# A change to a kernel

A Trainium2 kernel in raw Bass. Each change is traced through the code before it is run; then its result is given, and at the end why.

## The inputs

From the reference program:

~~~python
kernel_name = 'mk_gnn_resnorm_d2_gnn_r8_a79f28'
~~~

The reference program's inputs, by name, type and shape:

~~~text
x: float32 [12500, 64]
src: int32 [200000]
dst: int32 [200000]
edge_attr_16: float32 [200000, 16]
edge_attr_32: float32 [200000, 32]
L0_gnn_W_node: float32 [64, 64]
L0_gnn_W_edge: float32 [16, 4]
L0_gnn_attn_src: float32 [4, 16]
L0_gnn_attn_dst: float32 [4, 16]
L0_gnn_ln_gamma: float32 [64]
L0_gnn_ln_beta: float32 [64]
L1_gnn_W1: float32 [160, 128]
L1_gnn_b1: float32 [128]
L1_gnn_W2: float32 [128, 64]
L1_gnn_b2: float32 [64]
L1_gnn_Wn: float32 [64, 64]
L1_gnn_bn: float32 [64]
~~~

## The kernel

This version passes the check below. Parts that the changes do not touch are left out, as marked.

~~~python
from contextlib import ExitStack
import concourse.bass as bass
from concourse import mybir
F32 = mybir.dt.float32
BF16 = mybir.dt.bfloat16
I32 = mybir.dt.int32
ALU = mybir.AluOpType
ACT = mybir.ActivationFunctionType
AX = mybir.AxisListType
P = 128
N, E = 12500, 200000
D, H, HD = 64, 4, 16
F16, F32E = 16, 32
HID = 128
RECV = HID + D
SLOPE, EPS_SOFTMAX, EPS_LN = 0.2, 1e-8, 1e-5
LANE = 1568
NE = P * LANE
# ... lines 19 to 24 stand in the diff
ROW = D + 2 * H
ZCOL, MCOL = D, D + H
# ... lines 27 to 37 left out
def build(nc, x, xT2, src, dst, e16g, e32g, W_node, W_nodeT, W_edge, attn_src, attn_dst, gamma, beta,
          W1, b1, W2, b2, Wn, bn, out):
    table0 = nc.dram_tensor("table0", (NP, ROW), F32).ap()
    dst_term = nc.dram_tensor("dst_term", (NE, H), F32).ap()
    rows0 = nc.dram_tensor("rows0", (NE, ROW), F32).ap()
# ... lines 43 to 45 left out
    rows1 = nc.dram_tensor("rows1", (NE, HID), F32).ap()
    table0_q = table0.rearrange("(q b) c -> q b c", b=NB)
# ... lines 48 to 54 left out
    x_q = x.rearrange("(q b) c -> q b c", b=NB)
    out_q = out.rearrange("(q b) c -> q b c", b=NB)
    with ExitStack() as ctx:
        ctx.enter_context(nc.allow_non_contiguous_dma(reason="one column of the small tables: a few elements"))
        def sb(name, shape, dt=F32):
            return ctx.enter_context(nc.sbuf_tensor(name, shape, dt))
        def sem(name):
            return ctx.enter_context(nc.semaphore(name))
        ps = ctx.enter_context(nc.psum_tensor("ps", [P, 8, 512], F32))
        src_idx = sb("src_idx", [P, LANE], I32)
        same = sb("same", [P, LANE])
        node_wide = sb("node_wide", [P, NB * D])
        iota_q = sb("iota_q", [P, NC, P])
        below = sb("below", [P, NC, P])
        carry_sel = sb("carry_sel", [P, NC, P])
        zeros = sb("zeros", [P, ZERO_COLS])
        ident = sb("ident", [P, P])
        ones = sb("ones", [P, P])
# ... lines 73 to 76 left out
        acat = sb("acat", [D, 2 * H])
        wnT2 = sb("wnT2", [D, 2 * D])
# ... lines 79 to 87 stand in the diff
        lane_of = sb("lane_of", [P, NB])
        upto = sb("upto", [P, NB + 1])
        degree = sb("degree", [P, NB])
        has = sb("has", [P, NB])
        inv_deg = sb("inv_deg", [P, NB])
        tmp_nb = sb("tmp_nb", [P, NB])
# ... lines 94 to 100 stand in the diff
        lows = sb("lows", [P, NK + 2])
        eps = sb("eps", [P, 1])
        scrap = sb("scrap", [P, 64])
        carry0 = sb("carry0", [P, ROW])
        carry1 = sb("carry1", [P, D])
        lane_rows = sb("lane_rows", [P, ROW])
        ix = [sb(f"ix{s}", [P, C0], I32) for s in range(4)]
        end_ix = [sb(f"end_ix{r}", [P, NC], I32) for r in range(2)]
# ... lines 109 to 111 left out
        def part(arena, at, *shape):
            size = 1
            for s in shape:
                size *= s
            flat = arena[:, at:at + size]
            if len(shape) == 1:
                return flat
            if len(shape) == 2:
                return flat.rearrange("p (a b) -> p a b", b=shape[1])
            return flat.rearrange("p (a b c) -> p a b c", b=shape[1], c=shape[2])
        G0 = [part(edge_arena, s * C0 * ROW, C0, ROW) for s in range(RING0)]
        R0 = [part(edge_arena, (RING0 + r) * C0 * ROW, C0, ROW) for r in range(2)]
        W1R = C1 * HID
        G1 = [part(edge_arena, s * W1R, C1, HID) for s in range(RING1)]
        X1 = [part(edge_arena, (RING1 + s) * W1R, C1, HID) for s in range(RING1)]
        H1 = [part(edge_arena, (2 * RING1 + s) * W1R, C1, HID) for s in range(RING1)]
# ... lines 128 to 134 stand in the diff
        dst_lo = part(node_arena, LANE + LW // 2, LW // 2).bitcast(BF16)
        split_i = part(node_arena, LANE + LW, LANE).bitcast(I32)
        junk_v = part(node_arena, 2 * LANE + LW, LANE // 2).bitcast(BF16)
        junk_a = part(node_arena, 2 * LANE + LW + LANE // 2, LANE // 2).bitcast(BF16)
# ... lines 139 to 142 left out
        tab0 = [part(node_arena, at + r * 6 * ROW, 6, ROW) for r in range(2)]
        RG0 = [part(node_arena, r * NC * ROW, NC, ROW) for r in range(2)]
        xc = [part(node_arena, 1440 + r * NC * D, NC, D) for r in range(2)]
        hc = [part(node_arena, 2720 + r * NC * ROW, NC, ROW) for r in range(2)]
# ... lines 147 to 153 stand in the diff
        e8 = part(node_arena, 11536, NC, 2 * H)
        cc = part(node_arena, 11736, NC, ROW)
        z1 = part(node_arena, 11616, NC, H)
        z2 = part(node_arena, 11656, NC, H)
        mu = part(node_arena, 11696, NC)
        var = part(node_arena, 11706, NC)
        rstd = part(node_arena, 11716, NC)
        big_a = part(node_arena, 4160, H, P)
        big_b = part(node_arena, 4672, H, P)
# ... lines 163 to 170 stand in the diff
        fused_mm, fused_in = sem("fused_mm"), sem("fused_in")
        tab_mm, tab_out, tab_stored = sem("tab_mm"), sem("tab_out"), sem("tab_stored")
# ... lines 173 to 177 left out
        upto_ready, nodes_ready = sem("upto_ready"), sem("nodes_ready")
        dv = sem("dv")
# ... lines 180 to 191 left out
        end_ix_ready, rg0_in = sem("end_ix_ready"), [sem("rg0_in0"), sem("rg0_in1")]
        xh_in, node0_used = [sem("xh_in0"), sem("xh_in1")], sem("node0_used")
        sel_ready, carried, x_used = sem("sel_ready"), sem("carried"), sem("carried_used")
# ... lines 195 to 201 stand in the diff
        pss_stored, pds_stored, pds_scattered = [sem("pss_st0"), sem("pss_st1")], [sem("pds_st0"), sem("pds_st1")], [sem("pds_sc0"), sem("pds_sc1")]
        lane_recv_in = sem("lane_recv_in")
# ... lines 204 to 209 left out
        dv1, rows1_ready, recv_used = sem("dv1"), sem("rows1_ready"), sem("recv_used")
        rows1_stored = [sem(f"rows1_stored{s}") for s in range(RING1)]
# ... lines 212 to 221 stand in the diff
        def _(sp):
            sp.wait_ge(cleared, 1)
            small = [(wnT2[:, 0:D], W_nodeT), (wnT2[:, D:2 * D], W_nodeT),
                     (w0[0:D, 0:D], W_node), (w0[D:2 * D, ROW:ROW + D], W_node)]
            small += [(acat[HD * h:HD * h + HD, h:h + 1], attn_src[h, :].rearrange("(d a) -> d a", a=1)) for h in range(H)]
# ... lines 227 to 233 left out
            sp.dma_start(node_wide[:, :], xT2).then_inc(xT_in, 16)
# ... lines 235 to 242 left out
            for g, m in enumerate(TABG):
                sp.wait_ge(tab_out, g + 1)
                sp.dma_start(table0_q[:, 6 * g:6 * g + 2 * m, :], tab0[g % 2][:, 0:2 * m, :]).then_inc(tab_st[g % 2], 16)
            later = [(w1e_bd[F32E * j:F32E * j + F32E, HID * j:HID * j + HID], W1[2 * D:2 * D + F32E, :]) for j in range(G1E)]
# ... lines 247 to 254 stand in the diff
            for c in range(2):
                sp.dma_start(edge_terms[c][:, :, :], e16g[:, 4 * c:4 * c + 4, :]).then_inc(e16_in[c], 16)
# ... lines 257 to 259 left out
            sp.dma_start(node_wide[:, 0:LANE * H], dst_term_p).then_inc(terms_in, 16)
            def chunk0(c, slot, it):
# ... lines 262 to 266 left out
                if not (isinstance(c, int) and c + 2 >= K0):
                    sp.dma_start(edge_terms[par][:, :, :], e16g[:, bass.ds(c * 4 + 8, 4), :]).then_inc(e16_in[par], 16)
                sp.wait_ge(rows0_ready, c + 2)
                sp.dma_start(rows0_p[:, bass.ds(c * C0, C0), :], R0[par]).then_inc(rows0_stored[par], 16)
# ... lines 271 to 275 left out
            for par in range(2):
                sp.wait_ge(rows0_stored[par], 16 * (1 + K0 // 2 + (1 - par)))
# ... lines 278 to 297 stand in the diff
                sp.wait_ge(pds_scattered[r], 16 * (NB // 2 + 1))
# ... lines 299 to 302 left out
            def chunk1(c, s, loads):
                if loads:
                    sp.wait_ge(edge1_mm, c + 1)
                    sp.dma_start(edge_terms[s][:, 0:2, :], e32g[:, bass.ds(c * 2 + 2 * RING1, 2), :]).then_inc(e32_in[s], 16)
                    sp.wait_ge(recv_used, c + 2)
                    sp.dma_start(X1[s], recv_p[:, bass.ds(c * C1 + RING1 * C1, C1), :]).then_inc(recv_in[s], 16)
                sp.wait_ge(rows1_ready, c + 2)
                sp.dma_start(rows1_p[:, bass.ds(c * C1, C1), :], H1[s]).then_inc(rows1_stored[s], 16)
# ... lines 311 to 329 left out
        def _(pool):
# ... lines 331 to 374 left out
            with pool.Fori(0, (K0 - 1) // RING0 - 1) as it:
                for slot in range(RING0):
                    pool.wait_ge(nodes_ready, 1)
                    pool.wait_ge(ix0_ready, gather_turn)
                    pool.wait_ge(rows0_ready, free_turn)
                    pool.reg_add(gather_turn, gather_turn, 1)
                    pool.reg_add(free_turn, free_turn, 1)
                    gather0(slot)
# ... lines 383 to 389 stand in the diff
            def scatter_first(r):
                for b in range(NC):
                    pool.indirect_dma_start(recv_term, bass.IndirectOffsetOnAxis(ap=start_ix[r][:, b:b + 1], axis=0),
                                            PDs[r][:, b, :], None, bounds_check=NE - 1, oob_is_err=False).then_inc(pds_scattered[r], 16)
            for par in range(2):
# ... lines 395 to 418 stand in the diff
            def gather1(slot):
# ... lines 420 to 422 left out
            for r in range(2):
                pool.wait_ge(pss_stored[r], 16 * (NK // 2 + 1))
                pool.wait_ge(pds_stored[r], 16 * (NK // 2 + 1))
# ... lines 426 to 432 left out
            with pool.Fori(0, K1 // RING1 - 1) as it:
                for slot in range(RING1):
                    pool.wait_ge(nodes_ready, 1)
                    pool.wait_ge(ix1_ready, gather_turn)
                    pool.wait_ge(relu_done, free_turn)
                    pool.reg_add(gather_turn, gather_turn, 1)
                    pool.reg_add(free_turn, free_turn, 1)
                    gather1(slot)
            for s in range(RING1):
# ... lines 442 to 455 stand in the diff
                return pe.matmul(out_, lhsT, rhs, start=start, stop=stop)
            pe.wait_ge(weights_in, 16 * WEIGHT_DMAS_0)
            mm(ps[:, 7, 0:2 * H], wnT2[:, :], acat[:, :]).then_inc(fused_mm, 1)
            pe.wait_ge(xT_in, 16)
            pe.wait_ge(fused_in, 1)
            for g, m in enumerate(TABG):
                if g >= 4:
                    pe.wait_ge(tab_out, g - 3)
                for j in range(m):
                    pair = 3 * g + j
                    last = mm(ps[:, g % 4, j * 2 * ROW:(j + 1) * 2 * ROW], node_wide[:, pair * P:pair * P + P], w0[:, :])
                last.then_inc(tab_mm, 1)
            pe.wait_ge(seg_mm, 1)
            mm(ps[:, 7, 128:256], ones[:, :], below[:, 0, :]).then_inc(fused_mm, 1)
# ... lines 470 to 485 left out
            def scores(c, par, it2):
                pe.wait_ge(e16_in[par], it2 * 16 + 16)
                pe.wait_ge(edge_mm_free, c + 1)
                for g in range(4):
                    last = mm(ps[:, par, 32 * g:32 * g + 32], edge_terms[par][:, g, :], we_bd[:, :])
# ... lines 491 to 495 left out
            for step in range(2):
                pe.wait_ge(carry_ready, step + 1)
                for h in range(H):
                    if step == 0:
                        last = mm(ps[:, 2, h * P:h * P + P], ones[:, :], big_a[:, h, :])
                    else:
                        last = pe.transpose(ps[:, 3, h * P:h * P + P], big_c[:, h, :], ident[:, :])
                last.then_inc(carry_mm, 1)
            pe.wait_ge(carry_ready, 3)
            tail = R0[0][:, C0 - 1, :]
            for h in range(H):
                mm(ps[:, 4, h * HD:h * HD + HD], big_b[:, h, :], tail[:, h * HD:h * HD + HD])
# ... lines 508 to 537 stand in the diff
                pe.wait_ge(e32_in[s], it * 16 + 16)
                pe.wait_ge(pre_ready, c + 1)
                for g in range(2):
                    last = mm(ps[:, 2 * s + g, :], edge_terms[s][:, g, :], w1e_bd[:, :])
                last.then_inc(edge1_mm, 1)
            with pe.Fori(0, K1 // RING1) as it:
                for s in range(RING1):
                    edge1(it * RING1 + s, s, it)
            pe.wait_ge(rows1_ready, K1 + 1)
# ... lines 547 to 564 stand in the diff
                    node1(it * 2 + r, r, it)
        @block.scalar
        def _(act):
            def ix_copy(slot, cols, width, ready):
                act.activation(ix[slot][:, 0:width], src_idx[:, cols], ACT.Copy).then_inc(ready, 1)
            act.sem_inc(row_free[1], 1)
            act.sem_inc(pss_out, 2)
            act.sem_inc(cc_ready, 1)
# ... lines 573 to 577 left out
            with act.Fori(0, NB // 2) as j:
# ... lines 579 to 581 left out
                act.activation(lane_of[:, bass.ds(j * 2 + 1, 1)], row[:, LANE:LANE + 1], ACT.Copy).then_inc(row_free[1], 1)
# ... lines 583 to 592 left out
            for slot in range(RING1):
# ... lines 594 to 627 stand in the diff
                act.activation(H1[s], G1[s], ACT.Relu).then_inc(relu_done, 1)
                if copies:
                    ix_copy(s, bass.ds(c * C1 + RING1 * C1, C1), C1, ix1_ready)
            with act.Fori(0, K1 // RING1 - 1) as it:
                for s in range(RING1):
# ... lines 633 to 645 stand in the diff
            def link(ins):
                done[0] += 1
                ins.then_inc(dv, 1)
                dve.wait_ge(dv, done[0])
            tt, ts, stt, scan = dve.tensor_tensor, dve.tensor_scalar, dve.scalar_tensor_tensor, dve.tensor_tensor_scan
            dve.sem_inc(row_free[0], 1)
            dve.sem_inc(edge_mm_free, 2)
            dve.sem_inc(pds_out, 2)
# ... lines 654 to 659 stand in the diff
            dve.tensor_copy(w0[0:D, D:ROW], ps[0:D, 7, 0:2 * H])
            dve.tensor_copy(w0[D:2 * D, ROW + D:2 * ROW], ps[D:2 * D, 7, 0:2 * H]).then_inc(fused_in, 1)
            for g, m in enumerate(TABG):
# ... lines 663 to 665 left out
                bank = ps[:, g % 4, 0:2 * m * ROW].rearrange("p (b c) -> p b c", c=ROW)
                dve.tensor_copy(a_dst[:, 6 * g:6 * g + 2 * m, :], bank[:, :, MCOL:ROW])
                dve.tensor_copy(tab0[g % 2][:, 0:2 * m, :], bank).then_inc(tab_out, 1)
# ... lines 669 to 672 left out
            link(dve.tensor_copy(ends_i[:, 3:4], dst_i[:, LANE - 1:LANE]))
# ... lines 674 to 680 stand in the diff
            link(ts(split_i, dst_i, 0xFF00, None, ALU.bitwise_and))
            dve.tensor_copy(dst_hi[:, 0:LANE], split_i)
            link(ts(node_half[:, :], node_id[:, :], 0.5, None, ALU.add))
            def lanes_hot(k, r):
                link(ts(below[:, :, :], iota_q[:, :, :], lows[:, k], None, ALU.is_ge))
                stt(onehot[r], iota_q[:, :, :], nexts[:, k], below[:, :, :], ALU.is_lt, ALU.mult).then_inc(onehot_ready, 1)
# ... lines 687 to 741 left out
            def wide(ap, shape):
                return ap.to_broadcast(shape)
            def turn0(c, slot, it):
# ... lines 745 to 772 left out
                for h in range(H):
                    last = scan(R[:, :, ZCOL + h], wq[:, :, H + h], wq[:, :, h], before[:, ZCOL + h:ZCOL + h + 1], ALU.mult, ALU.add)
# ... lines 775 to 781 left out
            for h in range(H):
                last = ts(big_a[:, h, :], ident[:, :], tail[:, MCOL + h:MCOL + h + 1], None, ALU.mult)
            last.then_inc(carry_ready, 1)
# ... lines 785 to 788 left out
            tt(big_b, big_a, wide(mc.unsqueeze(2), [P, H, P]), ALU.subtract).then_inc(carry_exp, 1)
            dve.wait_ge(carry_exp, 2)
            tt(big_c, big_c, seg4, ALU.mult).then_inc(carry_ready, 1)
            dve.wait_ge(carry_mm, 2)
            dve.tensor_copy(big_b.rearrange("p h l -> p (h l)"), ps[:, 3, :]).then_inc(carry_ready, 1)
            dve.wait_ge(carry_mm, 3)
# ... lines 795 to 809 stand in the diff
            def chained(sem_, start, steps):
                n = [0]
                def chain(ins):
                    n[0] += 1
                    ins.then_inc(sem_, 1)
                    dve.wait_ge(sem_, start + n[0])
# ... lines 816 to 834 stand in the diff
                chain(dve.reciprocal(z1, z1))
                chain(tt(z1, z1, wide(has[:, bass.ds(k * NC, NC)].unsqueeze(2), [P, NC, H]), ALU.mult))
                for i in range(2):
                    last = tt(e8[:, :, H * i:H * i + H], f8[:, :, H * i:H * i + H], z1, ALU.mult)
# ... lines 839 to 873 stand in the diff
            HOLDS, STEPS1 = C1, 2 * C1 - 1
            def turn1(c, s, it, start, first=False, final=False):
# ... lines 876 to 908 left out
                for g in range(2):
                    part_g = G1[s][:, G1E * g:G1E * g + G1E, :].rearrange("p t f -> p (t f)")
                    last = tt(part_g, part_g, ps[:, 2 * s + g, :], ALU.add)
                last.then_inc(pre_ready, 1)
# ... lines 913 to 920 left out
            dve.wait_ge(rg0_in[0], 16 * NB // 2)
            dve.wait_ge(rg0_in[1], 16 * NB // 2)
            dve.tensor_copy(end_ix[0][:, :], end_idx[:, 0:NC])
# ... lines 924 to 954 stand in the diff
    from concourse.bass_utils import run_bass_kernel_spmd
    a = {k: np.ascontiguousarray(v) for k, v in inputs.items()}
    xp = np.concatenate([a["x"], np.zeros((NP - N, D), a["x"].dtype)])
# ... lines 958 to 980 left out
~~~

## The check

Each version is built for the chip and then run in the instruction-level simulator with its race detector on. The run must end, and the outputs must be finite and agree with the reference within bounds. A version can fail by a data race, a semaphore race, a deadlock, NaN or inf, wrong values, a read of memory that it has not written, or a refusal by the build. The simulator fills memory that was never written with NaN and refuses most reads of bytes that still belong to an earlier tile. The race detector takes semaphore waits and drains, with what follows from them, as order. Queue order serves between TensorE's matmuls and transposes, except in the row-tile case below; on another engine it does not order a compute instruction's write after an earlier compute instruction's read, whatever the distance. It also counts as data races, when nothing orders them, two engines on one PSUM bank and 32-partition quadrant, reads included; two matmuls from different row tiles of one tiling mode into one bank and quadrant; and two Pool instructions in which different Q7 cores both read or both write the same 16 partitions, the cores being counted from each operand's start partition. A wait on an engine's compute instruction covers its earlier compute instructions. Most reads of SBUF or PSUM bytes last written under another tensor's name are refused, padding included.

## Change 1, to the kernel above

~~~diff
--- before.py
+++ after.py
@@ -19,6 +19,7 @@
 NB = 100
 NP = P * NB
 NC = 10
+QUADS = [(0, 4), (4, 8), (8, NC)]
 NPC = NC // 2
 NK = NB // NC
 REAL_Q = N // NB
@@ -79,9 +80,9 @@
         we_bd = sb("we_bd", [P, G0E * H])
         w1e_bd = sb("w1e_bd", [P, G1E * HID])
         w1n = sb("w1n", [P, 2, 2 * HID + D])
+        bias_row = sb("bias_row", [1, RECV])
         w2 = sb("w2", [HID, D])
-        b1_bc = sb("b1_bc", [P, HID])
-        row_bc = sb("row_bc", [P, 4, D])
+        row_bc = sb("row_bc", [P, 3, D])
         a_dst = sb("a_dst", [P, NB, H])
         node_id = sb("node_id", [P, NB])
         node_half = sb("node_half", [P, NB])
@@ -94,7 +95,7 @@
         start_idx = sb("start_idx", [P, NB], I32)
         end_idx = sb("end_idx", [P, NB + 2 * NC], I32)
         ends_i = sb("ends_i", [P, 4], I32)
-        ends = sb("ends", [P, 5])
+        ends = sb("ends", [P, 6])
         k10 = sb("k10", [P, NK + 2])
         firsts = sb("firsts", [P, NK + 2])
         nexts = sb("nexts", [P, NK + 2])
@@ -128,7 +129,7 @@
         score = sb("score", [P, C0, H])
         expo = sb("expo", [P, C0, 2 * H])
         wq = sb("wq", [P, C0, 2 * H])
-        node_arena = sb("node_arena", [P, 12800])
+        node_arena = sb("node_arena", [P, 13120])
         dst_i = part(node_arena, 0, LANE).bitcast(I32)
         LW = LANE + 2
         dst_hi = part(node_arena, LANE, LW // 2).bitcast(BF16)
@@ -147,7 +148,7 @@
         PSs = [part(node_arena, 4160 + r * NC * HID, NC, HID) for r in range(2)]
         PDs = [part(node_arena, 6720 + r * NC * HID, NC, HID) for r in range(2)]
         ya = part(node_arena, 9280, NC, D)
-        yb = part(node_arena, 9920, NC, D)
+        x1c = [part(node_arena, (9920, 12456)[r], NC, D) for r in range(2)]
         sq = part(node_arena, 10560, NC, D)
         x1T = [part(node_arena, 11200 + j * P, P) for j in range(2)]
         f8 = part(node_arena, 11456, NC, 2 * H)
@@ -163,8 +164,10 @@
         big_c = part(node_arena, 5184, H, P)
         mc = part(node_arena, 5696, H)
         RG1 = [part(node_arena, r * NC * HID, NC, HID) for r in range(2)]
-        rgT = [part(node_arena, 2560 + j * P, P) for j in range(2)]
-        fin = [part(node_arena, 2816 + r * NC * D, NC, D) for r in range(2)]
+        rgT = [part(node_arena, 6560 + j * 4 * P, 4 * P) for j in range(len(QUADS))]
+        b2_part = part(node_arena, 0, NB, D)
+        fin = [part(node_arena, 2560 + r * NC * D, NC, D) for r in range(2)]
+        PAIRS = NB // 2
         weights_in, weights1_in = sem("weights_in"), sem("weights1_in")
         xT_in, dst_in, nexts_in, src_in, wraps_in = sem("xT_in"), sem("dst_in"), sem("nexts_in"), sem("src_in"), sem("wraps_in")
         cleared, consts = sem("cleared"), sem("consts")
@@ -195,7 +198,7 @@
         cc_ready, cc_free = sem("cc_ready"), sem("cc_free")
         dvn = sem("dvn")
         e8_ready, f8_ready = sem("e8_ready"), sem("f8_ready")
-        dev_ready, sq_ready, var_ready, std_ready = sem("dev_ready"), sem("sq_ready"), sem("var_ready"), sem("std_ready")
+        own_term, var_ready, std_ready = sem("own_term"), sem("var_ready"), sem("std_ready")
         x1_ready, x1T_mm, x1T_ready, send_mm, recv_mm = sem("x1_ready"), sem("x1T_mm"), sem("x1T_ready"), sem("send_mm"), sem("recv_mm")
         pss_out, pds_out = sem("pss_out"), sem("pds_out")
         start_ix_ready = sem("start_ix_ready")
@@ -212,10 +215,9 @@
         carry1_mm, carry1_cp = sem("carry1_mm"), sem("carry1_cp")
         rg1_in, rg1_used, end1_ix_ready = [sem("rg1_in0"), sem("rg1_in1")], sem("rg1_used"), sem("end1_ix_ready")
         sel1_ready, rgT_mm, rgT_ready, agg_mm, agg_used = sem("sel1_ready"), sem("rgT_mm"), sem("rgT_ready"), sem("agg_mm"), sem("agg_used")
-        dvf, dev1_ready, sq1_ready, var1_ready, std1_ready, fin_ready = sem("dvf"), sem("dev1_ready"), sem("sq1_ready"), sem("var1_ready"), sem("std1_ready"), sem("fin_ready")
+        dvf, var1_ready, std1_ready, fin_ready = sem("dvf"), sem("var1_ready"), sem("std1_ready"), sem("fin_ready")
         fin_stored = [sem("fin_stored0"), sem("fin_stored1")]
         block = ctx.enter_context(nc.Block())
-        PAIRS = NB // 2
         TABG = [min(3, PAIRS - 3 * g) for g in range((PAIRS + 2) // 3)]
         COLS = [(c, min(512, LANE + 1 - c)) for c in range(0, LANE + 1, 512)]
         @block.sync
@@ -247,8 +249,8 @@
             for j in range(2):
                 later += [(w1n[D * j:D * j + D, j, 0:HID], W1[0:D, :]), (w1n[D * j:D * j + D, j, HID:2 * HID], W1[D:2 * D, :]),
                           (w1n[D * j:D * j + D, j, 2 * HID:2 * HID + D], Wn)]
-            later += [(w2[:, :], W2), (b1_bc[:, :], b1.partition_broadcast(P))]
-            later += [(row_bc[:, i, :], v.partition_broadcast(P)) for i, v in enumerate((gamma, beta, b2, bn))]
+            later += [(w2[:, :], W2), (bias_row[:, 0:HID], b1.unsqueeze(0)), (bias_row[:, HID:RECV], bn.unsqueeze(0))]
+            later += [(row_bc[:, i, :], v.partition_broadcast(P)) for i, v in enumerate((gamma, beta, b2))]
             for a, b in later:
                 sp.dma_start(a, b).then_inc(weights1_in, 16)
             assert len(later) == WEIGHT_DMAS_1
@@ -278,20 +280,23 @@
             for r in range(2):
                 sp.dma_start(xc[r], x_q[:, r * NC:r * NC + NC, :]).then_inc(xh_in[r], 16)
                 sp.dma_start(hc[r], table0_q[:, r * NC:r * NC + NC, :]).then_inc(xh_in[r], 16)
-            def node0(k, r, loads):
+            def tables(k, r):
                 sp.wait_ge(pss_out, k * NPC + (NPC + 2))
                 sp.dma_start(table1s_q[:, bass.ds(k * NC, NC), :], PSs[r]).then_inc(pss_stored[r], 16)
                 sp.wait_ge(pds_out, k * NPC + (NPC + 2))
                 sp.dma_start(table1d_q[:, bass.ds(k * NC, NC), :], PDs[r]).then_inc(pds_stored[r], 16)
-                if loads:
-                    sp.wait_ge(node0_used, k + 1)
-                    sp.dma_start(xc[r], x_q[:, bass.ds(k * NC + 2 * NC, NC), :]).then_inc(xh_in[r], 16)
-                    sp.dma_start(hc[r], table0_q[:, bass.ds(k * NC + 2 * NC, NC), :]).then_inc(xh_in[r], 16)
-            with sp.Fori(0, NK // 2 - 1) as it:
-                for r in range(2):
-                    node0(it * 2 + r, r, True)
-            for k in (NK - 2, NK - 1):
-                node0(k, k % 2, False)
+            def node_rows(k, r):
+                sp.wait_ge(node0_used, k + 1)
+                sp.dma_start(xc[r], x_q[:, bass.ds(k * NC + 2 * NC, NC), :]).then_inc(xh_in[r], 16)
+                sp.dma_start(hc[r], table0_q[:, bass.ds(k * NC + 2 * NC, NC), :]).then_inc(xh_in[r], 16)
+            node_rows(0, 0)
+            with sp.Fori(0, NK // 2 - 2) as it:
+                for r in range(2):
+                    node_rows(it * 2 + (r + 1), 1 - r)
+                    tables(it * 2 + r, r)
+            node_rows(NK - 3, 1)
+            for k in range(NK - 4, NK):
+                tables(k, k % 2)
             for s in range(RING1):
                 sp.dma_start(edge_terms[s][:, 0:2, :], e32g[:, 2 * s:2 * s + 2, :]).then_inc(e32_in[s], 16)
             for r in range(2):
@@ -383,7 +388,7 @@
             pool.wait_ge(ix0_ready, K0)
             pool.wait_ge(rows0_ready, K0 - 3)
             gather0(0)
-            def gather_last(k, r, rows, RG, done):
+            def gather_last(r, rows, RG, done):
                 for b in range(NC):
                     pool.indirect_dma_start(RG[r][:, b, :], None, rows,
                                             bass.IndirectOffsetOnAxis(ap=end_ix[r][:, b:b + 1], axis=0)).then_inc(done[r], 16)
@@ -395,24 +400,28 @@
                 pool.wait_ge(rows0_stored[par], 16 * (1 + K0 // 2 + (1 - par)))
             for r in range(2):
                 pool.wait_ge(end_ix_ready, r + 1)
-                gather_last(r, r, rows0, RG0, rg0_in)
+                gather_last(r, rows0, RG0, rg0_in)
             pool.wait_ge(recv_zeroed, 32 * K0)
+            pool.wait_ge(end_ix_ready, 3)
+            gather_last(0, rows0, RG0, rg0_in)
             pool.reg_mov(gather_turn, 1)
-            pool.reg_mov(free_turn, 3)
+            pool.reg_mov(free_turn, 4)
             pool.reg_mov(out_turn, NPC + 2)
-            with pool.Fori(0, NK // 2 - 1) as it:
-                for r in range(2):
+            with pool.Fori(0, NK // 2 - 2) as it:
+                for r in range(2):
+                    pool.wait_ge(nodes_ready, 1)
+                    pool.wait_ge(end_ix_ready, free_turn)
+                    pool.reg_add(free_turn, free_turn, 1)
+                    gather_last(1 - r, rows0, RG0, rg0_in)
                     pool.wait_ge(nodes_ready, 1)
                     pool.wait_ge(pds_out, out_turn)
                     pool.wait_ge(start_ix_ready, gather_turn)
                     pool.reg_add(out_turn, out_turn, NPC)
                     pool.reg_add(gather_turn, gather_turn, 1)
                     scatter_first(r)
-                    pool.wait_ge(nodes_ready, 1)
-                    pool.wait_ge(end_ix_ready, free_turn)
-                    pool.reg_add(free_turn, free_turn, 1)
-                    gather_last(0, r, rows0, RG0, rg0_in)
-            for k in (NK - 2, NK - 1):
+            pool.wait_ge(end_ix_ready, NK)
+            gather_last(1, rows0, RG0, rg0_in)
+            for k in range(NK - 4, NK):
                 pool.wait_ge(pds_out, k * NPC + NPC + 2)
                 pool.wait_ge(start_ix_ready, k + 1)
                 scatter_first(k % 2)
@@ -442,14 +451,14 @@
                 pool.wait_ge(rows1_stored[s], 16 * (K1 // RING1 + 1))
             for r in range(2):
                 pool.wait_ge(end1_ix_ready, r + 1)
-                gather_last(r, r, rows1, RG1, rg1_in)
+                gather_last(r, rows1, RG1, rg1_in)
             pool.reg_mov(gather_turn, 3)
             with pool.Fori(0, NK // 2 - 1) as it:
                 for r in range(2):
                     pool.wait_ge(nodes_ready, 1)
                     pool.wait_ge(end1_ix_ready, gather_turn)
                     pool.reg_add(gather_turn, gather_turn, 1)
-                    gather_last(0, r, rows1, RG1, rg1_in)
+                    gather_last(r, rows1, RG1, rg1_in)
         @block.tensor
         def _(pe):
             def mm(out_, lhsT, rhs, start=True, stop=True):
@@ -508,30 +517,44 @@
                 last = mm(ps[:, 4, ZCOL + h:ZCOL + h + 1], big_b[:, h, :], tail[:, ZCOL + h:ZCOL + h + 1])
             last.then_inc(carry_mm, 1)
             pe.wait_ge(carry_ready, 4)
-            def node0(k, r, it):
+            def carry(k):
                 pe.wait_ge(sel_ready, k + 1)
                 pe.wait_ge(cc_ready, k + 1)
                 for b in range(NC):
                     last = mm(ps[:, b // 5, (b % 5) * ROW:(b % 5 + 1) * ROW], carry_sel[:, b, :], carry0[:, :])
                 last.then_inc(carried, 1)
+            def project(k, r, next_carry):
+                def turned(g):
+                    pe.transpose(ps[:, 2 + (r + g) % 2, 0:P], x1c[r][:, 2 * g:2 * g + 2, :].rearrange("p a b -> p (a b)"),
+                                 ident[:, :]).then_inc(x1T_mm, 1)
                 pe.wait_ge(x1_ready, k + 1)
-                for g in range(NC // 2):
+                turned(0)
+                for g in range(NPC):
                     turn = (r + g) % 2
-                    pe.transpose(ps[:, 2 + turn, 0:P], yb[:, 2 * g:2 * g + 2, :].rearrange("p a b -> p (a b)"),
-                                 ident[:, :]).then_inc(x1T_mm, 1)
-                    pe.wait_ge(x1T_ready, k * (NC // 2) + (g + 1))
+                    if g + 1 < NPC:
+                        turned(g + 1)
+                    pe.wait_ge(x1T_ready, k * NPC + (g + 1))
                     pe.wait_ge(pss_out, k * NPC + (g + 1))
                     for j in range(2):
                         last = mm(ps[:, 4 + turn, j * HID:(j + 1) * HID], x1T[turn], w1n[:, j, 0:HID])
                     last.then_inc(send_mm, 1)
                     pe.wait_ge(pds_out, k * NPC + (g + 1))
                     for j in range(2):
-                        last = mm(ps[:, 6 + turn, j * RECV:(j + 1) * RECV], x1T[turn], w1n[:, j, HID:HID + RECV])
+                        o = ps[:, 6 + turn, j * RECV:(j + 1) * RECV]
+                        mm(o, x1T[turn], w1n[:, j, HID:HID + RECV], True, False)
+                        last = mm(o, ones[0:1, :], bias_row[:, :], False, True)
                     last.then_inc(recv_mm, 1)
+                    if g == 2 and next_carry:
+                        carry(k + 2)
             pe.wait_ge(weights1_in, 16 * WEIGHT_DMAS_1)
-            with pe.Fori(0, NK // 2) as it:
-                for r in range(2):
-                    node0(it * 2 + r, r, it)
+            pe.wait_ge(own_term, 1)
+            carry(0)
+            carry(1)
+            with pe.Fori(0, NK // 2 - 1) as it:
+                for r in range(2):
+                    project(it * 2 + r, r, True)
+            for k in (NK - 2, NK - 1):
+                project(k, k % 2, False)
             pe.wait_ge(pss_out, NB // 2 + 2)
             pe.wait_ge(pds_out, NB // 2 + 2)
             def edge1(c, s, it):
@@ -547,18 +570,23 @@
             pe.wait_ge(pre_ready, K1 + RING1)
             mm(ps[:, 0, 0:P], H1[(K1 - 1) % RING1][:, C1 - 1, :], same_segT[:, :]).then_inc(carry1_mm, 1)
             pe.wait_ge(carry1_cp, 1)
-            mm(ps[:, 1, 0:D], rgT[0], w2[:, :]).then_inc(carry1_mm, 1)
+            mm(ps[:, 1, 0:D], rgT[0][:, 0:P], w2[:, :]).then_inc(carry1_mm, 1)
             pe.wait_ge(carry1_cp, 2)
             def node1(k, r, it):
+                pe.wait_ge(rg1_in[r], it * (16 * NC) + 16 * NC)
+                pe.wait_ge(rgT_ready, k * len(QUADS) + len(QUADS))
+                for n, (lo, hi) in enumerate(QUADS):
+                    for b in range(lo, hi):
+                        last = pe.transpose(ps[:, 4 + n, (b - lo) * P:(b - lo + 1) * P], RG1[r][:, b, :], ident[:, :])
+                    last.then_inc(rgT_mm, 1)
                 pe.wait_ge(sel1_ready, k + 1)
-                pe.wait_ge(rg1_in[r], it * (16 * NC) + 16 * NC)
                 pe.wait_ge(agg_used, k + 1)
-                for b in range(NC):
-                    pe.transpose(ps[:, 4 + b % 2, 0:P], RG1[r][:, b, :], ident[:, :]).then_inc(rgT_mm, 1)
-                    pe.wait_ge(rgT_ready, k * NC + (b + 1))
-                    o = ps[:, 2 * r + b // 5, (b % 5) * D:(b % 5 + 1) * D]
-                    mm(o, rgT[b % 2], w2[:, :], True, False)
-                    last = mm(o, carry_sel[:, b, :], carry1[:, :], False, True)
+                for n, (lo, hi) in enumerate(QUADS):
+                    pe.wait_ge(rgT_ready, k * len(QUADS) + (n + 1 + len(QUADS)))
+                    for b in range(lo, hi):
+                        o = ps[:, 2 * r + b // 5, (b % 5) * D:(b % 5 + 1) * D]
+                        mm(o, rgT[n][:, (b - lo) * P:(b - lo + 1) * P], w2[:, :], True, False)
+                        last = mm(o, carry_sel[:, b, :], carry1[:, :], False, True)
                 last.then_inc(agg_mm, 1)
             with pe.Fori(0, NK // 2) as it:
                 for r in range(2):
@@ -594,34 +622,55 @@
                 ix_copy(slot, slice(slot * C1, slot * C1 + C1), C1, ix1_ready)
             act.wait_ge(carry_exp, 1)
             act.activation(big_c, big_b, ACT.Exp).then_inc(carry_exp, 1)
-            def node0(k, r, it):
+            def root(turn, variance, std):
+                act.wait_ge(variance, turn + 1)
+                act.activation(rstd, var, ACT.Sqrt, bias=eps[:, 0:1], scale=1.0 / D).then_inc(std, 1)
+            def carries_out(k):
                 act.wait_ge(carried, k + 1)
                 act.wait_ge(cc_free, k + 1)
                 act.activation(cc.rearrange("p (a b) c -> p a (b c)", a=2), ps[:, 0:2, 0:5 * ROW], ACT.Copy).then_inc(cc_ready, 1)
+            def project(k, r, pairs):
+                for g in pairs:
+                    turn = (r + g) % 2
+                    pair = slice(2 * g, 2 * g + 2)
+                    act.wait_ge(x1T_mm, k * NPC + (g + 1 + NPC))
+                    act.activation(x1T[turn], ps[:, 2 + turn, 0:P], ACT.Copy).then_inc(x1T_ready, 1)
+                    act.wait_ge(send_mm, k * NPC + (g + 1))
+                    act.activation(PSs[r][:, pair, :].rearrange("p b f -> p (b f)"), ps[:, 4 + turn, 0:2 * HID],
+                                   ACT.Copy).then_inc(pss_out, 1)
+                    bank = ps[:, 6 + turn, 0:2 * RECV].rearrange("p (b f) -> p b f", f=RECV)
+                    act.wait_ge(recv_mm, k * NPC + (g + 1))
+                    act.activation(PDs[r][:, pair, :], bank[:, :, 0:HID], ACT.Copy)
+                    act.activation(node_wide[:, bass.ds(k * (NC * D) + 2 * g * D, 2 * D)].rearrange("p (b f) -> p b f", f=D),
+                                   bank[:, :, HID:RECV], ACT.Copy).then_inc(pds_out, 1)
+            def slots(k, r, it):
+                act.wait_ge(pss_stored[r], it * 16 + 16)
+                act.wait_ge(pds_stored[r], it * 16 + 16)
+                act.wait_ge(pds_scattered[r], it * (16 * NC) + 16)
+                act.reg_add(spare, spare, 1)
+                act.activation(start_ix[r][:, :], start_idx[:, bass.ds(k * NC, NC)], ACT.Copy).then_inc(start_ix_ready, 1)
+            def turn(k, r, it, last=False):
                 act.wait_ge(e8_ready, k + 1)
                 act.activation(f8, e8, ACT.Exp).then_inc(f8_ready, 1)
-                for n in range(2):
-                    norm(k * 2 + n, dev_ready, sq_ready, var_ready, std_ready)
-                act.wait_ge(pss_stored[r], it * 16 + 16)
-                act.wait_ge(x1_ready, k + 1)
-                act.reg_add(spare, spare, 1)
-                for g in range(NC // 2):
-                    turn = (r + g) % 2
-                    act.wait_ge(x1T_mm, k * (NC // 2) + (g + 1))
-                    act.activation(x1T[turn], ps[:, 2 + turn, 0:P], ACT.Copy).then_inc(x1T_ready, 1)
-                    act.wait_ge(send_mm, k * NPC + (g + 1))
-                    act.activation(PSs[r][:, 2 * g:2 * g + 2, :].rearrange("p b f -> p (b f)"), ps[:, 4 + turn, 0:2 * HID],
-                                   ACT.Copy).then_inc(pss_out, 1)
-            def norm(turn, dev, squares, variance, std):
-                act.wait_ge(dev, turn + 1)
-                act.activation(sq, ya, ACT.Square).then_inc(squares, 1)
-                act.wait_ge(variance, turn + 1)
-                act.activation(rstd, var, ACT.Sqrt, bias=eps[:, 0:1], scale=1.0 / D).then_inc(std, 1)
+                if r is not None:
+                    slots(k - 1, r, it)
+                    project(k - 1, r, (0, 1, 2))
+                root(k * 2, var_ready, std_ready)
+                if not last:
+                    carries_out(k + 1)
+                if r is not None:
+                    project(k - 1, r, (3, 4))
+                root(k * 2 + 1, var_ready, std_ready)
             spare = act.alloc_register("spare")
             act.reg_mov(spare, 0)
-            with act.Fori(0, NK // 2) as it:
-                for r in range(2):
-                    node0(it * 2 + r, r, it)
+            carries_out(0)
+            turn(0, None, None)
+            with act.Fori(0, NK // 2 - 1) as it:
+                for r in range(2):
+                    turn(it * 2 + (r + 1), r, it)
+            turn(NK - 1, 0, NK // 2 - 1, last=True)
+            slots(NK - 1, 1, NK // 2 - 1)
+            project(NK - 1, 1, range(NPC))
             def turn1(c, s, it, copies):
                 act.wait_ge(rows1_stored[s], it * 16 + 16)
                 act.wait_ge(pre_ready, c + (1 + RING1))
@@ -633,13 +682,20 @@
                     turn1(it * RING1 + s, s, it, True)
             for c in range(K1 - RING1, K1):
                 turn1(c, c % RING1, c // RING1, False)
-            def node1(k):
-                for b in range(NC):
-                    act.wait_ge(rgT_mm, k * NC + (b + 1))
-                    act.activation(rgT[b % 2], ps[:, 4 + b % 2, 0:P], ACT.Copy).then_inc(rgT_ready, 1)
-                norm(k, dev1_ready, sq1_ready, var1_ready, std1_ready)
-            with act.Fori(0, NK) as k:
-                node1(k)
+            def turned(k, r):
+                for n, (lo, hi) in enumerate(QUADS):
+                    act.wait_ge(rgT_mm, k * len(QUADS) + (n + 1))
+                    act.activation(rgT[n][:, 0:(hi - lo) * P], ps[:, 4 + n, 0:(hi - lo) * P], ACT.Copy).then_inc(rgT_ready, 1)
+                act.activation(end_ix[r][:, :], end_idx[:, bass.ds(k * NC + 2 * NC, NC)], ACT.Copy).then_inc(end1_ix_ready, 1)
+            act.wait_ge(carry1_cp, 2)
+            turned(0, 0)
+            with act.Fori(0, NK // 2 - 1) as it:
+                for r in range(2):
+                    turned(it * 2 + (r + 1), 1 - r)
+                    root(it * 2 + r, var1_ready, std1_ready)
+            turned(NK - 1, 1)
+            root(NK - 2, var1_ready, std1_ready)
+            root(NK - 1, var1_ready, std1_ready)
         @block.vector
         def _(dve):
             done = [0]
@@ -654,6 +710,8 @@
             dve.sem_inc(cc_free, 1)
             dve.sem_inc(pre_ready, RING1)
             dve.sem_inc(agg_used, 2)
+            dve.sem_inc(x1T_mm, NPC)
+            dve.sem_inc(rgT_ready, len(QUADS))
             dve.memset(end_idx[:, NB:NB + 2 * NC], 0)
             dve.memset(R0[1][:, C0 - 1, :], 0.0).then_inc(rows0_ready, 1)
             dve.wait_ge(fused_mm, 1)
@@ -674,7 +732,9 @@
             dve.tensor_copy(ends[:, 0:4], ends_i[:, :])
             link(dve.tensor_copy(ends[:, 4:5], ends_i[:, 0:1]))
             link(dve.memset(ends[0:1, 4:5], -1.0))
-            for table, col in ((firsts, 0), (nexts, 1), (lows, 4)):
+            link(tt(ends[:, 5:6], ends[:, 0:1], ends[:, 1:2], ALU.is_equal))
+            link(stt(ends[:, 5:6], ends[:, 5:6], float(4 * NP), ends[:, 0:1], ALU.mult, ALU.add))
+            for table, col in ((firsts, 5), (nexts, 1), (lows, 4)):
                 ts(table[:, :], k10[:, :], ends[:, col:col + 1], -1.0, ALU.subtract, ALU.mult)
             link(ts(split_i, dst_i, 0xFF, None, ALU.bitwise_and))
             link(dve.tensor_copy(dst_lo[:, 0:LANE], split_i))
@@ -795,15 +855,13 @@
             dve.tensor_copy(carry0[:, 0:MCOL], ps[:, 4, 0:MCOL])
             dve.tensor_copy(carry0[:, MCOL:ROW], mc).then_inc(carry_ready, 1)
             dve.sem_inc(end_ix_ready, 2)
-            def choose(k, chain, ready):
-                chain(ts(below[:, :, :], iota_q[:, :, :], nexts[:, bass.ds(k, 1)], None, ALU.is_lt))
-                stt(carry_sel[:, :, :], iota_q[:, :, :], firsts[:, bass.ds(k, 1)], below[:, :, :],
-                    ALU.is_equal, ALU.mult).then_inc(ready, 1)
-            def norm(chain, turn, dev, squares, variance, std):
+            def choose(k, ready):
+                ts(carry_sel[:, :, :], iota_q[:, :, :], firsts[:, bass.ds(k, 1)], None, ALU.is_equal).then_inc(ready, 1)
+            def norm(chain, turn, variance, std):
                 chain(dve.tensor_reduce(mu, ya, AX.X, ALU.add))
                 chain(ts(mu, mu, 1.0 / D, None, ALU.mult))
-                tt(ya, ya, wide(mu.unsqueeze(2), [P, NC, D]), ALU.subtract).then_inc(dev, 1)
-                dve.wait_ge(squares, turn + 1)
+                chain(tt(ya, ya, wide(mu.unsqueeze(2), [P, NC, D]), ALU.subtract))
+                chain(tt(sq, ya, ya, ALU.mult))
                 dve.tensor_reduce(var, sq, AX.X, ALU.add).then_inc(variance, 1)
                 dve.wait_ge(std, turn + 1)
                 chain(dve.reciprocal(rstd, rstd))
@@ -816,19 +874,21 @@
                 def end():
                     assert n[0] == steps, n[0]
                 return chain, end
-            STEPS0 = 23
-            def node0(k, r, it):
+            STEPS0 = 24
+            def node0(k, r, it, first=False, more=True):
                 chain, end = chained(dvn, k * STEPS0, STEPS0)
-                choose(k, chain, sel_ready)
+                RG, x1 = RG0[r], x1c[r]
+                if more:
+                    dve.wait_ge(carried, k + 1)
+                    choose(k + 1, sel_ready)
                 dve.wait_ge(rg0_in[r], it * (16 * NC) + 16 * NC)
                 dve.wait_ge(cc_ready, k + 2)
                 dve.wait_ge(xh_in[r], it * 32 + 32)
-                RG = RG0[r]
                 chain(tt(z1, RG[:, :, MCOL:ROW], cc[:, :, MCOL:ROW], ALU.max))
                 tt(e8[:, :, 0:H], RG[:, :, MCOL:ROW], z1, ALU.subtract)
                 tt(e8[:, :, H:2 * H], cc[:, :, MCOL:ROW], z1, ALU.subtract).then_inc(e8_ready, 1)
                 dve.wait_ge(f8_ready, k + 1)
-                chain(tt(z1, RG[:, :, ZCOL:MCOL], f8[:, :, 0:H], ALU.mult))
+                tt(z1, RG[:, :, ZCOL:MCOL], f8[:, :, 0:H], ALU.mult)
                 chain(tt(z2, cc[:, :, ZCOL:MCOL], f8[:, :, H:2 * H], ALU.mult))
                 chain(tt(z1, z1, z2, ALU.add))
                 chain(ts(z1, z1, EPS_SOFTMAX, None, ALU.add))
@@ -839,35 +899,38 @@
                 chain(last)
                 heads = lambda a: a.rearrange("p b (h d) -> p b h d", d=HD)
                 tt(heads(ya), heads(RG[:, :, 0:D]), wide(e8[:, :, 0:H].unsqueeze(3), [P, NC, H, HD]), ALU.mult)
-                chain(tt(heads(yb), heads(cc[:, :, 0:D]), wide(e8[:, :, H:2 * H].unsqueeze(3), [P, NC, H, HD]), ALU.mult))
+                chain(tt(heads(sq), heads(cc[:, :, 0:D]), wide(e8[:, :, H:2 * H].unsqueeze(3), [P, NC, H, HD]), ALU.mult))
                 dve.sem_inc(cc_free, 1)
                 ts(end_ix[r][:, :], end_idx[:, bass.ds(k * NC + 2 * NC, NC)], 1.0, None, ALU.mult).then_inc(end_ix_ready, 1)
-                chain(tt(ya, ya, yb, ALU.add))
+                chain(tt(ya, ya, sq, ALU.add))
                 chain(tt(ya, ya, hc[r][:, :, 0:D], ALU.add))
-                norm(chain, k * 2, dev_ready, sq_ready, var_ready, std_ready)
+                norm(chain, k * 2, var_ready, std_ready)
                 chain(tt(ya, ya, wide(rstd.unsqueeze(2), [P, NC, D]), ALU.mult))
                 chain(tt(ya, ya, wide(row_bc[:, 0:1, :], [P, NC, D]), ALU.mult))
                 chain(tt(ya, ya, wide(row_bc[:, 1:2, :], [P, NC, D]), ALU.add))
                 chain(tt(ya, ya, xc[r], ALU.add))
                 dve.sem_inc(node0_used, 1)
-                norm(chain, k * 2 + 1, dev_ready, sq_ready, var_ready, std_ready)
-                chain(tt(yb, ya, wide(rstd.unsqueeze(2), [P, NC, D]), ALU.mult))
-                dve.sem_inc(x1_ready, 1)
-                dve.wait_ge(pds_scattered[r], it * (16 * NC) + 16)
-                dve.wait_ge(pds_stored[r], it * 16 + 16)
-                ts(start_ix[r][:, :], start_idx[:, bass.ds(k * NC, NC)], 1.0, None, ALU.mult).then_inc(start_ix_ready, 1)
-                for g in range(NPC):
-                    bank = ps[:, 6 + (r + g) % 2, 0:2 * RECV].rearrange("p (b f) -> p b f", f=RECV)
-                    pair = slice(2 * g, 2 * g + 2)
-                    dve.wait_ge(recv_mm, k * NPC + (g + 1))
-                    tt(PDs[r][:, pair, :], bank[:, :, 0:HID], wide(b1_bc[:, :].unsqueeze(1), [P, 2, HID]), ALU.add)
-                    tt(node_wide[:, bass.ds(k * (NC * D) + 2 * g * D, 2 * D)].rearrange("p (b f) -> p b f", f=D),
-                       bank[:, :, HID:RECV], yb[:, pair, :], ALU.add).then_inc(pds_out, 1)
+                norm(chain, k * 2 + 1, var_ready, std_ready)
+                if not first:
+                    dve.wait_ge(x1T_mm, k * NPC)
+                tt(x1, ya, wide(rstd.unsqueeze(2), [P, NC, D]), ALU.mult).then_inc(x1_ready, 1)
                 end()
             dve.wait_ge(weights1_in, 16 * WEIGHT_DMAS_1)
-            with dve.Fori(0, NK // 2) as it:
-                for r in range(2):
-                    node0(it * 2 + r, r, it)
+            for j in range(2):
+                own = w1n[D * j:D * j + D, j, 2 * HID:2 * HID + D]
+                last = tt(own, own, ident[D * j:D * j + D, D * j:D * j + D], ALU.add)
+            last.then_inc(own_term, 1)
+            choose(0, sel_ready)
+            node0(0, 0, 0, first=True)
+            with dve.Fori(0, NK // 2 - 1) as it:
+                for r in range(2):
+                    node0(it * 2 + (r + 1), 1 - r, it + r)
+            node0(NK - 1, 1, NK // 2 - 1, more=False)
+            dve.wait_ge(pds_out, NB // 2 + 2)
+            dve.wait_ge(pss_stored[0], 16 * (NK // 2 + 1))
+            own = node_wide[:, :].rearrange("p (b d) -> p b d", d=D)
+            link(tt(b2_part, wide(has[:, :].unsqueeze(2), [P, NB, D]), wide(row_bc[:, 2:3, :], [P, NB, D]), ALU.mult))
+            link(tt(own, own, b2_part, ALU.add))
             link(dve.memset(H1[RING1 - 1][:, C1 - 1, :], 0.0))
             dve.sem_inc(rows1_ready, 1)
             dve.wait_ge(lane_recv_in, 16)
@@ -924,31 +987,30 @@
             link(dve.tensor_copy(end_ix[1][:, :], end_idx[:, NC:2 * NC]))
             dve.sem_inc(end1_ix_ready, 2)
             dve.wait_ge(carry1_mm, 1)
-            dve.tensor_copy(rgT[0], ps[:, 0, 0:P]).then_inc(carry1_cp, 1)
+            dve.tensor_copy(rgT[0][:, 0:P], ps[:, 0, 0:P]).then_inc(carry1_cp, 1)
             dve.wait_ge(carry1_mm, 2)
             dve.tensor_copy(carry1[:, :], ps[:, 1, 0:D]).then_inc(carry1_cp, 1)
-            STEPS2 = 8
-            def node1(k, r, it):
+            STEPS2 = 7
+            def node1(k, r, it, more=True):
                 chain, end = chained(dvf, k * STEPS2, STEPS2)
-                choose(k, chain, sel1_ready)
                 five = lambda a: a.rearrange("p (a b) d -> p a b d", b=5)
-                per_node = lambda a: a[:, bass.ds(k * NC, NC)]
                 dve.wait_ge(agg_mm, k + 1)
-                ts(end_ix[r][:, :], end_idx[:, bass.ds(k * NC + 2 * NC, NC)], 1.0, None, ALU.mult).then_inc(end1_ix_ready, 1)
-                tt(sq, wide(per_node(has).unsqueeze(2), [P, NC, D]), wide(row_bc[:, 2:3, :], [P, NC, D]), ALU.mult)
+                if more:
+                    choose(k + 1, sel1_ready)
                 chain(tt(five(ya), ps[:, 2 * r:2 * r + 2, 0:5 * D].rearrange("p a (b d) -> p a b d", d=D),
-                         wide(per_node(inv_deg).rearrange("p (a b) -> p a b", b=5).unsqueeze(3), [P, 2, 5, D]), ALU.mult))
+                         wide(inv_deg[:, bass.ds(k * NC, NC)].rearrange("p (a b) -> p a b", b=5).unsqueeze(3), [P, 2, 5, D]), ALU.mult))
                 dve.sem_inc(agg_used, 1)
-                chain(tt(ya, ya, sq, ALU.add))
                 chain(tt(ya, ya, node_wide[:, bass.ds(k * (NC * D), NC * D)].rearrange("p (b d) -> p b d", d=D), ALU.add))
-                chain(tt(ya, ya, wide(row_bc[:, 3:4, :], [P, NC, D]), ALU.add))
-                norm(chain, k, dev1_ready, sq1_ready, var1_ready, std1_ready)
+                norm(chain, k, var1_ready, std1_ready)
                 dve.wait_ge(fin_stored[r], it * 16 + 16)
                 tt(fin[r], ya, wide(rstd.unsqueeze(2), [P, NC, D]), ALU.mult).then_inc(fin_ready, 1)
                 end()
-            with dve.Fori(0, NK // 2) as it:
+            choose(0, sel1_ready)
+            with dve.Fori(0, NK // 2 - 1) as it:
                 for r in range(2):
                     node1(it * 2 + r, r, it)
+            node1(NK - 2, 0, NK // 2 - 1)
+            node1(NK - 1, 1, NK // 2 - 1, more=False)
 def kernel(**inputs):
     import numpy as np
     import concourse.bacc as bacc
~~~

### Trace

1. Hunks in order.
 - QUADS splits 10 blocks into 4, 4, 2.
 - bias_row [1,192] is new, b1_bc goes, row_bc has 3 rows, and `ends` has 6 columns.
 - node_arena grows to 13120 columns; x1c, rgT, b2_part and fin are laid out in it.
 - own_term replaces the dev/sq semaphores.
 - The bias DMAs change. SP splits into tables and node_rows, and Pool gathers one block ahead.
 - PE gets carry and project, with a K=1 bias matmul in banks 6 and 7; node1 transposes into banks 4 to 6.
 - ScalarE takes over start_ix, PDs and node_wide.
 - VectorE gets sentinel firsts, a shorter choose, a new norm, STEPS0=24, a b2 pass and STEPS2=7.

2. Builder counts. `later` loses one b1 entry and one of four row_bc entries, and gains two bias_row entries: 1+1+4=6 becomes 1+2+3=6, so WEIGHT_DMAS_1 still holds.
 - norm now chains reduce, scale, subtract, square and reciprocal, which is 5.
 - node0 chains: max, z2, add, eps, reciprocal, has, last, heads(sq), two adds = 10; norm = 15; four = 19; norm = 24. This equals STEPS0.
 - node1: 2+5=7, equal to STEPS2.

3. Space. The arena adds 1280 bytes, bias_row 768 and ends 8; b1_bc returns 512 and row_bc 256. The net growth is about 1.3 KiB per partition, and the total cannot be formed from the printed lines.

4. Sentinel. Does dropping `below` from choose change values? The old product was iota==first and iota<next. `ends[:,5]` adds 4*NP to first when first equals next, which pushes it outside the iota range. If the ends are sorted, first<next otherwise, and the product is unchanged. Each of the two new steps is linked.

5. Carry pipeline, first trips. carry(0) needs sel_ready 1 from `choose(0, sel_ready)` and cc_ready 1 from ScalarE's initial increment. It gives carried 1. node0(0) then runs choose(1), and carries_out(0) lifts cc_ready to 2, so carry(1) proceeds.
 - In turn(0), carries_out(1) needs carried 2 and cc_free 2; the latter comes after node0(0) has read cc. It lifts cc_ready to 3, which node0(1) awaits.
 - Middle: project(3) issues carry(5) after g=2. That needs sel_ready 6 from the start of node0(4) and cc_ready 6 from carries_out(4), which turn(4) runs after project(3,(0,1,2)). PE had already issued what those three need, so there is no cycle.
 - Last: carry(9) comes from project(7), and node0(9) skips choose.

6. x1c reuse. node0(k) waits `x1T_mm, k * NPC`. With 5 preloaded, k=2 waits for 10, which is all five transposes of block 0. For k=9 it waits for 45, meaning blocks 0 to 7. x1c[1] spans 12456..13096, after cc ends at 12456, and stays inside 13120.

7. Transpose banks. Within a block, turned(g+1) reuses the bank of g-1, whose x1T_ready PE already awaited. Across blocks, turned(0) of k+1 uses the bank of g=3 of k, also awaited. x1T[turn] is rewritten only after x1T_mm of g+2, a PE instruction issued after the matmuls of g. The Trainium skill's TensorE page says MATMULs start and complete in program order, so that wait covers them.

8. Bias matmul. ones[0:1,:] and bias_row both start at partition 0; they extend a group whose first matmul starts it. Group j=1 starts in the same bank only after j=0 has finished, so the cleared bits cost nothing. weights1_in guards bias_row.

9. SP and Pool counts. node_rows runs 0, 1..6, 7, loading blocks 2 to 9; tables runs 0..5, then 6..9. Pool gathers blocks 0, 1, 2, then six with free_turn 4..9, then one at 10, ten in all. Scatters run 0..5, then 6..9. The tallies agree.

10. start_ix and PDs on ScalarE. slots(k,r,it) waits for pss_stored, pds_stored and pds_scattered of that parity before start_ix, PSs or PDs is rewritten. For block 9 the pss_stored[1] wait is 4*16+16=80, which covers stores through block 7 and not block 9's own store.

11. The b2 pass. Its lines are `b2_part = part(node_arena, 0, NB, D)` and, on VectorE, `dve.wait_ge(pds_out, NB // 2 + 2)`, `dve.wait_ge(pss_stored[0], 16 * (NK // 2 + 1))`, then a write of b2_part.
 - b2_part covers columns 0 to 6400. RG0, xc and hc lie in 0..4160, and node0(9) has consumed them.
 - PSs[0] is 4160..5440. Its last store is block 8, and 96 on pss_stored[0] is the count after the preload and five stores. That part is closed.
 - PSs[1] is 5440..6720, so 5440..6400 is overwritten too. Who reads it last? SP's `sp.dma_start(table1s_q[...], PSs[r]).then_inc(pss_stored[r], 16)` for block 9, r=1, issued once pss_out reaches 9*5+7=52.

12. Is that read ordered before the write by another route? pds_out 52 comes from ScalarE after its last PDs and node_wide copies; it says the PSs[1] writes are over, nothing about SP's DMA reading them.
 - pss_stored[0] at 96 is block 8's store, issued before block 9's. The DMA page says completion is not FIFO per issuing engine.
 - node0(9) waits on rg0_in, cc_ready, xh_in, f8_ready, std_ready and x1T_mm, and none follows from pss_stored[1].
 - Pool does wait on pss_stored[1] at 96, but VectorE waits on no Pool result between node0(9) and this write.
 - So the DMA read of columns 5440..6400 and the VectorE write are unordered. In time they fall close together, since both are released near the final pds_out.

13. Remaining places. rgT at 6560..8096 lies over PSs[1] and PDs. It is first written after rg1_in, whose gathers follow Pool's waits on both stored semaphores. PE's rgT_ready waits, preloaded by 3, keep banks 4 to 6 apart, and ScalarE's carry1_cp wait protects rgT[0]. own_term precedes every use of the altered w1n.

14. Weighing. Counts, bank turns and the carry hand-off hold, and no cycle appears. The unguarded overwrite of PSs[1] by b2_part against block 9's store to table1s is unordered on every schedule. The forecast is a data race in SBUF at the b2 pass.

Verdict before the run: it fails with a data race (chance of passing: 5 in 100).

### Result

The version failed with a data race.

~~~text
RaceCondition: Single-core race (core 0)
WRITE(node_arena) without proper synchronization with prior op READ(node_arena) that updates pss_st1 to 96, but this WRITE only waited on pss_st1 >= 80. The prior op is SDMA packets on HWDGE queue of SP (qSPDynamicHW) engines 0,1,2,3,4,5,6,7,8,9,10,11,12,13,14,15 (#310 on engine 0).
Prior Instruction I-405 :  SP DMACopy wait:S[pss_out]>=52 out=[dt.float32@table1s_set+11520:[[12800, 128], [1, 1280]]] in=[dt.float32@node_arena_set+5440:[[13120, 128], [1, 1280]]] queue=qSPDynamicHW mode=Copy oob_is_err=True cce_op=AluOpType.bypass single_packet=False ant_dge_precooked=True  update:S[pss_st1]+=16
Current Instruction I-5458 : DVE TensorTensor wait:S[pss_st0]>=96 out=[dt.float32@node_arena_set:[[13120, 128], [1, 6400]]] in=[dt.float32@has_set:[[100, 128], [1, 100], [0, 64]], dt.float32@row_bc_set+128:[[192, 128], [0, 100], [1, 64]]] op=AluOpType.mult  update:S[dv]++1
~~~

## Trying a fix

Steps 11 and 12 found it: I-405 is block 9's table1s store from node_arena column 5440, raising pss_st1 to 96; I-5458 writes columns 0 to 6400 after waiting pss_st0 only. The same kind of slip stands in node1: its first `ya` write no longer follows a chained choose, so nothing orders it after the previous `fin` read.

~~~diff
--- before.py
+++ after.py
@@ -928,5 +928,6 @@
             node0(NK - 1, 1, NK // 2 - 1, more=False)
             dve.wait_ge(pds_out, NB // 2 + 2)
-            dve.wait_ge(pss_stored[0], 16 * (NK // 2 + 1))
+            for r in range(2):
+                dve.wait_ge(pss_stored[r], 16 * (NK // 2 + 1))
             own = node_wide[:, :].rearrange("p (b d) -> p b d", d=D)
             link(tt(b2_part, wide(has[:, :].unsqueeze(2), [P, NB, D]), wide(row_bc[:, 2:3, :], [P, NB, D]), ALU.mult))
@@ -998,8 +999,8 @@
                 if more:
                     choose(k + 1, sel1_ready)
-                chain(tt(five(ya), ps[:, 2 * r:2 * r + 2, 0:5 * D].rearrange("p a (b d) -> p a b d", d=D),
+                chain(tt(five(sq), ps[:, 2 * r:2 * r + 2, 0:5 * D].rearrange("p a (b d) -> p a b d", d=D),
                          wide(inv_deg[:, bass.ds(k * NC, NC)].rearrange("p (a b) -> p a b", b=5).unsqueeze(3), [P, 2, 5, D]), ALU.mult))
                 dve.sem_inc(agg_used, 1)
-                chain(tt(ya, ya, node_wide[:, bass.ds(k * (NC * D), NC * D)].rearrange("p (b d) -> p b d", d=D), ALU.add))
+                chain(tt(ya, sq, node_wide[:, bass.ds(k * (NC * D), NC * D)].rearrange("p (b d) -> p b d", d=D), ALU.add))
                 norm(chain, k, var1_ready, std1_ready)
                 dve.wait_ge(fin_stored[r], it * 16 + 16)
~~~

The wait for 96 on pss_stored[1] covers the preload and five stores, so it can be met before b2_part is written. In node1 the first product goes to `sq`, whose last reader the std1_ready wait covers; its chained wait also covers the previous `fin` read before `ya` is rewritten. STEPS2 stays 7 and no space is added. The risk is a later fault in the second layer that the first race hid. Chance of passing: 86 in 100.

The patched version passed the check.

The run confirms that the patched version passes the check; it was not run on a chip. The `pss_stored[1]` wait cures the reported race and gives up the overlap of the b2 pass with block 9's `PSs[1]` store. The move to `sq` gives up nothing, but no run tested it alone, so no run shows that it was needed. In the cause, "after waiting pss_st0 only" is too narrow: `pds_out` is awaited just before.

## Why change 1 failed

The deciding rule comes from the message and the DMA page: VectorE's overwrite is ordered after a DMA's read when VectorE's waits bring that DMA's full completion count, directly or through a wait that follows from it, and completion is not FIFO per issuing engine. Before the change, no b2 pass wrote over these slots. A chip could store b2 values as node rows (not run).

The second rule is the check's: on VectorE, queue order does not put a write after an earlier read. Formerly the chained `below` step supplied that order in `node1`.

The trace in hindsight. The forecast was right; steps 11 and 12 decided it, with the exact buffer, block and missing count.

False details:
- Step 3, "ends 8": one fp32 column adds 4 bytes.
- Step 5, "carries_out(4), which turn(4) runs after project(3": `turn(k)` runs `carries_out(k + 1)`, so `turn(3)` runs it after `project(2, ...)`. `turn(4)` runs `carries_out(5)`.
- Step 12, "none follows from pss_stored[1]": this holds for the counts 80 and 96, but not for 64. `f8_ready` for block 9 comes from `turn(9)`, which ScalarE runs after the wait for 64 in `slots(7, 1, 3)`.
- Step 13, rgT "first written after rg1_in": VectorE's `tensor_copy(rgT[0][:, 0:P], ...)` comes first, after `carry1_mm` 1.

Step 13 also passed over the `ya` reuse in `node1`, likely a second race in the failing version, which no run reported.

The result settles that the waits before the b2 pass bring only `pss_st1 >= 80`. Step 4 rested on sorted ends, and step 3's total on lines left out.

To carry over. When a new whole-table buffer is laid over a double-buffered arena, list every slot it covers and require that the writer's waits bring, directly or through another wait, the final completion count of each slot's last DMA. When a chained step is removed from a loop, look for the unchained read that its wait had been covering.
